# A change to a kernel

A Trainium2 kernel in Tile. Each change is traced through the code before it is run; then its result is given, and at the end why.

## The inputs

From the reference program:

~~~python
kernel_name = 'mk_gnn_resnorm_d1_gnn_r8_14d9f1'
_drawn_inputs = setup_inputs
def setup_inputs(seed: int=0):
    np.random.seed(seed)
    _w = jnp.asarray
    def _rec_inputs():
        import jax
        import jax.numpy as jnp
        _gk = jax.random.key(seed)
        x = -0.0006008 + 1.001 * jax.random.normal(jax.random.fold_in(_gk, 1), (6250, 256), jnp.float32)
        src = jax.random.randint(jax.random.fold_in(_gk, 2), (100000,), 0, 6250, jnp.int32)
        dst = jax.random.randint(jax.random.fold_in(_gk, 3), (100000,), 0, 6250, jnp.int32)
        _o = jnp.argsort(dst, stable=True)
        src = src[_o]
        dst = dst[_o]
        return (x, src, dst)
    x, src, dst = _rec_inputs()
    def _L0_gnn_setup():
        import jax, jax.numpy as jnp
        import numpy as np
        N_NODES = 1250
        N_EDGES = 40000
        D = 256
        key = jax.random.key(seed)
        k1, k2, k3, k4, k5 = jax.random.split(key, 5)
        x = jax.random.normal(k1, (N_NODES, D), dtype=jnp.float32)
        src = jax.random.randint(k2, (N_EDGES,), 0, N_NODES, dtype=jnp.int32)
        dst = jax.random.randint(k3, (N_EDGES,), 0, N_NODES, dtype=jnp.int32)
        s = 1.0 / np.sqrt(D)
        theta_w = jax.random.uniform(k4, (D, D), jnp.float32, -s, s)
        theta_b = jnp.zeros((D,), jnp.float32)
        phi_w = jax.random.uniform(k5, (D, D), jnp.float32, -s, s)
        phi_b = jnp.zeros((D,), jnp.float32)
        return {'x': x, 'src': src, 'dst': dst, 'theta_w': theta_w, 'theta_b': theta_b, 'phi_w': phi_w, 'phi_b': phi_b}
    _L0_gnn_all = _L0_gnn_setup()
    _L0_gnn_in = {k: v for k, v in _L0_gnn_all.items() if k in ('theta_w', 'theta_b', 'phi_w', 'phi_b')}
    del _L0_gnn_all
    return {'x': x, 'src': src, 'dst': dst, 'L0_gnn_theta_w': _L0_gnn_in['theta_w'], 'L0_gnn_theta_b': _L0_gnn_in['theta_b'], 'L0_gnn_phi_w': _L0_gnn_in['phi_w'], 'L0_gnn_phi_b': _L0_gnn_in['phi_b']}
def setup_inputs(seed=0):
    import zlib
    import numpy as np
    out = dict(_drawn_inputs(seed))
    spreads = {'L0_gnn_theta_b': (0.0, 0.1), 'L0_gnn_phi_b': (0.0, 0.1)}
    factors = {}
    for name, (base, spread) in spreads.items():
        noise = np.random.default_rng([zlib.crc32(name.encode()), seed]).standard_normal(out[name].shape)
        drawn = base * np.exp(spread * noise) if base else spread * noise
        out[name] = jnp.asarray(drawn.astype(out[name].dtype))
    for name, factor in factors.items():
        out[name] = (out[name] * factor).astype(out[name].dtype)
    return out
~~~

## The kernel

This version passes the check below. Parts that the changes do not touch are left out, as marked.

~~~python
from contextlib import ExitStack
import concourse.bass as bass
import concourse.tile as tile
from concourse import mybir
from concourse._compat import with_exitstack
FP = mybir.dt.float32
I32 = mybir.dt.int32
I16 = mybir.dt.int16
BF = mybir.dt.bfloat16
HF = mybir.dt.float16
FR = mybir.dt.float32r
AF = mybir.ActivationFunctionType
ALU = mybir.AluOpType
AX = mybir.AxisListType
PSUM = bass.MemoryType.PSUM
DRAM = bass.MemoryType.DRAM
P = 128
BIG2 = 3.0e38
# ... lines 19 to 25 stand in the diff
TILES = 44
LIST = 257
WINDOW = 872
R = 36
ROWS = 127
KB = 3
SLOT = 512
DVE_HOTS = 1
SPREAD = 0.97
PAUSE = 160
CHOICE_R = 24
WORD = 1 << 13
TABLE_BITS = 10
SLOT_BITS = 9
P_BITS = 7
# ... lines 41 to 44 left out
X_AHEAD = 4
# ... lines 46 to 48 left out
LEAD = 2
STEPS_BITS = 3
OWN_LIST = 316
LIST_CHUNK = 256
LIST_GROUPS = (LIST + STEPS - 1) // STEPS
# ... lines 54 to 63 left out
PARTS = 2
# ... lines 65 to 76 left out
def load_chunks(queue, t, dst, steps, total):
    queue.dma_start(t[1 : P - 1, :], flat(dst, steps - 1, [[steps, P - 2], [1, steps + 2]]))
    queue.dma_start(t[0:1, 1:], flat(dst, 0, [[steps, 1], [1, steps + 1]]))
    first = (P - 1) * steps - 1
    n = min(total - first, steps + 2)
    queue.dma_start(t[P - 1 : P, :n], flat(dst, first, [[steps, 1], [1, n]]))
def sort_edges(nc, pool, psum, src, dst, src_sorted, dst_sorted, ident):
# ... lines 84 to 98 left out
    first = keys[0].bitcast(I32)
    nc.vector.tensor_scalar(d, d, ID_BITS, KEY_OFFSET, op0=ALU.logical_shift_left, op1=ALU.bitwise_or)
    nc.vector.tensor_tensor(first, d, s, op=ALU.bitwise_or)
    at = 0
# ... lines 103 to 107 left out
        at = 1 - at
# ... lines 109 to 114 left out
        at = 1 - at
    flips = pool.tile([P, width], I32, name="sort_flips")
    for k in range(1, SORT_BITS + 1):
# ... lines 118 to 124 left out
        if (1 << j) >= width:
            transpose()
            while (1 << j) >= width:
# ... lines 128 to 130 left out
        while j >= 0:
# ... lines 132 to 138 left out
def general_path(tc, x, theta_w, pick, bias_terms, out, b_rows, src_list, dst_list, ident, n_edges):
    nc = tc.nc
    N, D = x.shape
# ... lines 142 to 146 left out
    KC = D // P
    x_main = x[: P * Q, :].rearrange("(p q) d -> p q d", q=Q)
    out_main = out[: P * Q, :].rearrange("(p q) d -> p q d", q=Q)
    with ExitStack() as ctx:
        const = ctx.enter_context(tc.tile_pool(name="g_const", bufs=1))
        dram = ctx.enter_context(tc.tile_pool(name="g_dram", bufs=1, space=DRAM))
        work = ctx.enter_context(tc.tile_pool(name="g_work", bufs=2))
        gathered = ctx.enter_context(tc.tile_pool(name="g_gathered", bufs=2))
        psum = ctx.enter_context(tc.tile_pool(name="g_psum", bufs=2, space=PSUM))
        ps_place = ctx.enter_context(tc.tile_pool(name="g_ps_place", bufs=1, space=PSUM))
        maxima = dram.tile([P * T, D], FP, name="g_maxima")
# ... lines 158 to 193 left out
        offset = const.tile([P, NT], FP, name="g_offset")
# ... lines 195 to 198 left out
        first = const.tile([P, 1], FP, name="g_first")
        nc.vector.tensor_copy(first, chunk[:, 0:1])
        nc.vector.memset(first[0:1, :], -1.0)
        low = const.tile([P, NT], FP, name="g_low")
        nc.vector.tensor_scalar(low, offset, -1.0, first, op0=ALU.mult, op1=ALU.add)
# ... lines 204 to 243 left out
        for i, c in enumerate((chunk[:, T - 1 : T], chunk[:, 0:1])):
# ... lines 245 to 255 left out
        for t0 in range(0, T, GENERAL_STEPS):
            g = gathered.tile([P, GENERAL_STEPS, D], FP, name="g_g")
            for i in range(GENERAL_STEPS):
                t = t0 + i
                nc.gpsimd.indirect_dma_start(
                    out=g[:, i, :],
                    out_offset=None,
                    in_=b_rows,
                    in_offset=bass.IndirectOffsetOnAxis(ap=src_i[:, t : t + 1], axis=0),
                )
            for i in range(GENERAL_STEPS):
                t = t0 + i
                if last is not None:
# ... lines 269 to 272 left out
            nc.sync.dma_start(maxima_t[:, t0 : t0 + GENERAL_STEPS, :], g)
# ... lines 274 to 276 left out
        tails = work.tile([P, KC, P], FP, name="g_tails", bufs=1)
        nc.vector.tensor_copy(tails, ps)
        capped = work.tile([P, KC, P], FP, name="g_capped", bufs=1)
        def capped_tails(to, i, n):
            caps_i = carry_caps[:, i : i + 1, :n].to_broadcast([P, KC, n])
            nc.vector.tensor_tensor(to, tails[:, :, :n], caps_i, op=ALU.min)
        for i in range(7):
            s = 1 << i
            capped_tails(capped[:, :, : P - s], i, P - s)
            nc.vector.tensor_tensor(tails[:, :, s:], tails[:, :, s:], capped[:, :, : P - s], op=ALU.max)
        capped_tails(capped[:, :, 1:], 7, P - 1)
        nc.vector.memset(capped[:, :, 0:1], -BIG2)
        carry = psum.tile([P, KC, P], FP, name="g_ps")
        for k in range(KC):
            nc.tensor.transpose(carry[:, k, :], capped[:, k, :], ident)
        heads = work.tile([P, D], FP, name="g_heads", bufs=1)
        at_heads = bass.IndirectOffsetOnAxis(ap=head_i[:, 0:1], axis=0)
        nc.gpsimd.indirect_dma_start(out=heads, out_offset=None, in_=maxima, in_offset=at_heads)
        nc.vector.tensor_tensor(heads, heads, carry.rearrange("p k n -> p (k n)"), op=ALU.max)
        nc.gpsimd.indirect_dma_start(out=maxima, out_offset=at_heads, in_=heads, in_offset=None)
# ... lines 297 to 348 left out
def gnn_kernel(ctx: ExitStack, tc: tile.TileContext, x, src, dst, theta_w, theta_b, phi_w, phi_b, out):
    nc = tc.nc
    N, D = x.shape
    E = src.shape[0]
    T = -(-E // P)
    KC = D // P
# ... lines 355 to 359 left out
    T1 = FIRST_STEPS
    TR = TILES * R
    SLOT_ROWS = (KB - 1) * P + ROWS
    NS = -(-N // SLOT_ROWS)
    CW = 1024
    CHUNKS = [(at, min(CW, OWN - at)) for at in range(0, OWN, CW)]
    EDGES = 1 << SORT_BITS
    NONE_1 = P * T1
    slot_code = lambda i: i + i // SLOT_ROWS * (SLOT - SLOT_ROWS)
    assert D == 2 * P and LEFT1 > 0 and OWN % 512 == 0 and TILES < 64 and P * T1 < E and WINDOW < E
    assert (P - 1) * T + 1 < E <= P * T and N < ID_MASK and P * T <= EDGES and E + 8 * P <= EDGES
    assert SLOT * NS <= slot_code(WORD - 1) < 1 << 15 and N < WORD and WORD << TABLE_BITS == 1 << 23 and SLOT == 1 << SLOT_BITS and P == 1 << P_BITS and SLOT_ROWS < SLOT and KB == 3 and ROWS == P - 1 and WINDOW <= 8 * P and OWN_LIST * P < 1 << 20
    BATCH_S = 2
    assert STEPS == 1 << STEPS_BITS and 3 * BATCH_S * CHOICE_R * TILES // 2 + TR <= 6 * WINDOW and LIST_CHUNK + 1 == LIST and LIST_CHUNK % STEPS == 0 and 3 * (BACK + LIST_CHUNK) <= WINDOW and BACK == R - 2 and CARRY_GROUPS * STEPS >= BACK and BACK + LIST_CHUNK <= OWN_LIST and R == 36 and CHOICE_R == 24 and OWN_LIST <= 512 and 1536 < TR <= 1536 + OWN_LIST
    const = ctx.enter_context(tc.tile_pool(name="const", bufs=1))
    dram = ctx.enter_context(tc.tile_pool(name="dram", bufs=1, space=DRAM))
    body = ctx.enter_context(ExitStack())
    ps_misc = body.enter_context(tc.tile_pool(name="ps_misc", bufs=2, space=PSUM))
    b_rows = dram.tile([N, D], FP, name="b_rows")
# ... lines 379 to 384 stand in the diff
    chosen_rows = dram.tile([NS, OWN], HF, name="chosen_rows")
    maxima_1t = maxima_1[: P * T1, :].rearrange("(p t) d -> p t d", t=T1)
    maxima_2t = maxima_2[1 : 1 + P * LIST_CHUNK, :].rearrange("(g p t) d -> g p t d", p=P, t=STEPS)
    carried_2t = maxima_2[1 + P * LIST_CHUNK :, :].rearrange("(p o) d -> p o d", o=1)
    LAST = (1, Q1, 1)
    def shares(width):
        main = ((1, Q1), (2, TILES))
        return [LAST] + [(part, j, min(width, n - j)) for part, n in main for j in range(0, n, width)]
    def node_rows(t, part, j0, n):
        if (part, j0, n) == LAST:
            return t[P * Q1 : N1, :].rearrange("p (o d) -> p o d", o=1)
        base, tiles = (0, Q1) if part == 1 else (N1, TILES)
        return flat(t, (base + j0) * D, [[tiles * D, P], [D, n], [1, D]])
    def present(t, part, j0, n):
        return t[: LEFT1 if (part, j0, n) == LAST else P, :n, :]
# ... lines 400 to 409 left out
    def behind_in_order(one, name, reason):
        after = mybir.DependencyInfo(mybir.DependencyClass.NoSync, mybir.DependencyReason.DATA)
        tc.add_manual_dep(one.ins, name, after, reason=reason)
    def in_turn(one):
        if latest[0] is not None:
            behind_in_order(one, latest[0], "GpSimd's order")
        latest[0] = one.ins.name
    def indirect(out, in_, in_offset=None, out_offset=None):
        in_turn(nc.gpsimd.indirect_dma_start(out=out, out_offset=out_offset, in_=in_, in_offset=in_offset))
        return latest[0]
    used = []
    held = [False]
    def gather(to, table, offsets, wait_for=None):
        one = nc.gpsimd.indirect_dma_start(
            out=to, out_offset=None, in_=table, in_offset=bass.IndirectOffsetOnAxis(ap=offsets, axis=0)
        )
        in_turn(one)
        if wait_for is not None:
            after = mybir.DependencyInfo(mybir.DependencyClass.Sync, mybir.DependencyReason.DATA)
            tc.add_manual_dep(one.ins, wait_for, after, reason="rows that are used")
        issued = latest[0]
# ... lines 431 to 438 stand in the diff
        in_turn(iota(pause, 1, 0, 0))
    src_1 = const.tile([P, T1], I32, name="src_1")
    nc.sync.dma_start(src_1, flat(src, 0, [[T1, P], [1, T1]]))
    gathered = body.enter_context(tc.tile_pool(name="gathered", bufs=RING))
    groups = [(t0, min(STEPS, T1 - t0)) for t0 in range(0, T1, STEPS)]
    of_x = range(X_GROUPS)
# ... lines 445 to 455 stand in the diff
    search = early.enter_context(tc.tile_pool(name="search", bufs=1))
    ids = search.tile([P, T + 2], FP, name="ids")
    starts = search.tile([P, P], FP, name="starts")
    ident = const.tile([P, P], FP, name="ident")
    in_turn(nc.gpsimd.memset(ident, 0.0))
    in_turn(
        nc.gpsimd.affine_select(
            out=ident,
            in_=ident,
            compare_op=ALU.not_equal,
            fill=1.0,
            base=0,
            pattern=[[-1, P]],
            channel_multiplier=1,
# ... lines 470 to 474 left out
    gather_group(of_x[0], x, 0, EARLY_STEPS)
    dst_1 = search.tile([P, T1 + 2], I32, name="dst_1")
# ... lines 477 to 481 left out
    load_chunks(nc.scalar, dst_1, dst, T1, E)
# ... lines 483 to 487 left out
    def add_up(per_partition, to):
        ps = misc()[0:1, 0:1]
        nc.tensor.matmul(ps, per_partition, ones, start=True, stop=True)
        nc.vector.tensor_copy(to, ps)
# ... lines 492 to 507 left out
    tables = body.enter_context(ExitStack())
    index = tables.enter_context(tc.tile_pool(name="index", bufs=1, side="right"))
# ... lines 510 to 512 left out
    def search_edges():
# ... lines 514 to 521 left out
        one = nc.vector.tensor_tensor(descents, dst_i[:, : T + 1], dst_i[:, 1:], op=ALU.is_gt)
        behind_in_order(one, found.ins.name, "search ahead of the edges' order")
        nc.vector.tensor_reduce(n_descents, descents, AX.X, ALU.add)
        cut = 2 * D
        for i, (a, b, n) in enumerate(((cut, T + 2, T), (0, cut, cut))):
            pp = misc()
            search_product[0] = nc.tensor.matmul(pp[:, : b - a], hot0, ids[:, a:b], start=True, stop=True).ins.name
# ... lines 529 to 533 left out
        one = nc.vector.tensor_scalar(window, counts[:, 0:1], float(E - WINDOW), None, op0=ALU.min)
        nc.vector.tensor_scalar(bad[:, 0:1], end, float(WINDOW), None, op0=ALU.is_lt)
        window_found[0] = one.ins.name
# ... lines 537 to 540 left out
    gather_group(of_x[0], x, EARLY_STEPS)
    ids_1 = const.tile([P, T1 + 3], FP, name="ids_1")
    one = nc.vector.tensor_copy(ids_1[:, : T1 + 2], dst_1)
    behind_in_order(one, window_found[0], "search ahead of the first part")
    early.close()
    for i in of_x[1:]:
        gather_group(i, x)
    iota(ids_1[:, T1 + 2 :], 0, 0, T1)
    start, chunk, after = ids_1[:, T1 + 2 :], ids_1[:, 1 : T1 + 1], ids_1[:, T1 + 1 : T1 + 2]
    caps_1 = const.tile([P, T1], FP, name="caps_1")
    nc.vector.tensor_tensor(caps_1, chunk, ids_1[:, :T1], op=ALU.is_equal)
    nc.vector.tensor_scalar(caps_1, caps_1, 0.5, BIG2, op0=ALU.subtract, op1=ALU.mult)
    last = {1: None, 2: None}
    latest_part = [None]
    latest_product = [None]
    list_done = [None]
    ahead_of_run = [None]
    latest_run = [None]
    pinned = [False]
    def run_steps(part, g, ks, caps, t0, gathers=(), carry_row=None):
        for k in ks:
            t = t0 + k if part == 1 else LIST_CHUNK - 1 - t0 - k
            if last[part] is not None:
                if t < 0:
                    one = nc.vector.tensor_tensor(g[:, k, :], last[part], carry_row, op=ALU.max)
                else:
                    one = nc.vector.scalar_tensor_tensor(
                        g[:, k, :], last[part], caps[:, t : t + 1], g[:, k, :], op0=ALU.min, op1=ALU.max
# ... lines 569 to 587 stand in the diff
    bias_terms = const.tile([P, D], FR, name="bias_terms")
    pick = const.tile([P, P], FR, name="pick")
    with (
        tc.tile_pool(name="prep", bufs=1) as prep,
        tc.tile_pool(name="x_in", bufs=X_AHEAD) as x_in,
        tc.tile_pool(name="b_out", bufs=2) as b_out,
        tc.tile_pool(name="ps_t", bufs=3, space=PSUM) as ps_t,
        tc.tile_pool(name="ps_b", bufs=3, space=PSUM) as ps_b,
    ):
        w_in = prep.tile([P, 2, KC, D], FP, name="w_in")
        for i, w in enumerate((phi_w, theta_w)):
            nc.sync.dma_start(w_in[:, i], w.rearrange("(c p) k -> p c k", p=P))
        biases = prep.tile([P, 2, D], FP, name="biases")
        nc.vector.tensor_sub(w_in[:, 0], w_in[:, 0], w_in[:, 1])
        for i in range(2):
            for c in range(KC):
# ... lines 604 to 607 left out
                if i == 1:
                    behind_in_order(weights_made, window_found[0], "search ahead of theta")
        def bias_and_pads():
            for i, b in enumerate((theta_b, phi_b)):
# ... lines 612 to 616 left out
            behind_in_order(one, weights_made.ins.name, "weights ahead of the bias")
# ... lines 618 to 631 left out
            behind_in_order(one, weights_made.ins.name, "weights ahead of the bias")
            nc.vector.tensor_copy(pick, pick_one.to_broadcast([P, P]))
        def x_transposed(rows):
            w = rows.shape[1]
            ps = ps_t.tile([P, 2, KC, P], FP, name="ps_xt")
            for h in range(w):
                for k in range(KC):
                    one = nc.tensor.transpose(ps[:, h, k, :], rows[:, h, k * P : (k + 1) * P], ident)
                    behind_in_order(one, search_product[0], "search ahead of B")
            x_t = prep.tile([P, 2, KC, P], FP, name="x_t", bufs=3)
            nc.scalar.copy(x_t[:, :w], ps[:, :w])
            return x_t
        def b_of(to, rows, kept=None):
            n = rows.shape[1]
            x_t = x_transposed(rows)
            if kept is not None:
                nc.sync.dma_start(kept, x_t[:, :n].rearrange("p h k n -> p (h k n)"))
            ps = ps_b.tile([P, 2, D], FP, name="ps_b")
            for h in range(n):
                for k in range(KC):
                    nc.tensor.matmul(
                        ps[:, h, :], x_t[:, h, k, :], weights[:, k, 0, :], start=(k == 0), stop=(k == KC - 1)
                    )
            nc.scalar.copy(to, ps[:, :n, :])
        def x_group(i):
# ... lines 657 to 662 stand in the diff
            n = share[2]
            x_q = x_in.tile([P, 4, D], FP, name="x_q")
            if share == LAST:
                nc.vector.memset(x_q[:, 0, :], 0.0)
            x_loaded = nc.sync.dma_start(present(x_q, *share), node_rows(x, *share)).ins.name
            b_sb = b_out.tile([P, 4, D], FP, name="b_sb")
            for i in range(0, n, 2):
                w = min(2, n - i)
                at = (share[1] + i) * KC * P
                kept = x_columns[:, at : at + w * KC * P] if share[0] == 2 else None
                b_of(b_sb[:, i : i + w, :], x_q[:, i : i + w, :], kept)
            nc.scalar.dma_start(node_rows(b_rows, *share), present(b_sb, *share))
        for i in of_x:
            x_group(i)
    acc_pool = body.enter_context(tc.tile_pool(name="accs", bufs=1))
    acc = acc_pool.tile([P, KC, OWN], FP, name="acc")
    fetch = body.enter_context(ExitStack())
    ps_fetch = fetch.enter_context(tc.tile_pool(name="ps_fetch", bufs=3, space=PSUM))
# ... lines 681 to 683 left out
    offset = const.tile([P, NT1], FP, name="offset")
    iota(offset[:, :Q1], 1, 0, 0)
    nc.vector.memset(offset[:, Q1:], 0.0)
    first = const.tile([P, 1], FP, name="first")
    nc.vector.tensor_copy(first, chunk[:, 0:1])
    nc.vector.memset(first[0:1, :], -1.0)
    low = const.tile([P, NT1], FP, name="low")
    nc.vector.tensor_scalar(low, offset, -1.0, first, op0=ALU.mult, op1=ALU.add)
# ... lines 692 to 705 left out
    def node_place(j):
        cols = columns[:, j // Q1, :]
        hot = work.tile([P, P], FP, name="hot_1")
        nc.vector.tensor_scalar(hot, cols, low[:, j : j + 1], None, op0=ALU.is_ge)
        nc.vector.scalar_tensor_tensor(hot, cols, high[:, j : j + 1], hot, op0=ALU.is_lt, op1=ALU.mult)
        yield
        pp = misc()
        one = nc.tensor.matmul(pp[:, : T1 + 2], hot, ids_1[:, 1:], start=True, stop=True)
        if latest_product[0] is not None:
            behind_in_order(one, latest_product[0], "slots ahead of the places")
        for i in range(2):
            junk = work.tile([P, T1], BF, name="junk_1")
            nc.scalar.activation(
                junk, pp[:, :T1], AF.Sign, bias=upper[:, i, j : j + 1], scale=-1.0, accum_out=signs[:, i, j : j + 1]
            )
        nc.scalar.copy(origin[:, j : j + 1], pp[:, T1 + 1 : T1 + 2])
        yield
    def last_or_none(to, last_place, has, none):
        nc.vector.scalar_tensor_tensor(last_place, last_place, float(-none), has, op0=ALU.add, op1=ALU.mult)
        nc.vector.tensor_scalar(last_place, last_place, float(none), float(none), op0=ALU.add, op1=ALU.min)
        nc.vector.tensor_scalar(to, last_place, 0.0, None, op0=ALU.max)
    def places_1():
# ... lines 728 to 730 left out
        nc.vector.tensor_scalar(place, signs[:, 0, :], 0.5, 0.5 * T1 - 1.0, op0=ALU.mult, op1=ALU.add)
        nc.vector.tensor_tensor(place, place, origin, op=ALU.add)
        last_or_none(place_1, place, has, NONE_1)
    def chunk_heads():
        scratch = work.tile([P, T1], FP, name="scratch", bufs=1)
# ... lines 736 to 742 left out
        rows = work.tile([P, 2, P], FP, name="capped", bufs=1)
        for i, c in enumerate((chunk[:, T1 - 1 : T1], chunk[:, 0:1])):
# ... lines 745 to 751 left out
    def tails_1():
        tails = work.tile([P, KC, P], FP, name="tails", bufs=1)
        ps = misc().rearrange("p (a n) -> p a n", n=P)
        for k in range(KC):
            nc.tensor.transpose(ps[:, k, :], last[1][:, k * P : (k + 1) * P], ident)
        for k in range(KC):
            nc.vector.tensor_tensor_scan(tails[:, k, :], carry_caps[:, 0, :], ps[:, k, :], -BIG2, ALU.min, ALU.max)
        capped = work.tile([P, KC, P], FP, name="capped", bufs=1)
        caps = carry_caps[:, 1:2, 1:].to_broadcast([P, KC, P - 1])
        nc.vector.tensor_tensor(capped[:, :, 1:], tails[:, :, : P - 1], caps, op=ALU.min)
        nc.vector.memset(capped[:, :, 0:1], -BIG2)
        return capped
    def heads_1(capped):
        carry = misc()
        for k in range(KC):
            one = nc.tensor.transpose(carry[:, k * P : (k + 1) * P], capped[:, k, :], ident)
# ... lines 768 to 774 stand in the diff
        yield
        one = nc.vector.tensor_tensor(heads, heads, carried, op=ALU.max)
        behind_in_order(one, latest[0], "rows that are there")
        yield
        indirect(maxima_1, heads, out_offset=at_heads)
    def table(name, dtype=FP):
        return index.tile([P, TR], dtype, name=name)
    by_rank = "p (r j) -> p r j"
    by_node = "p (j r) -> p j r"
    words, work_1, work_2, order = (table(n) for n in ("words", "work_1", "work_2", "order"))
    word = words.bitcast(I32)
    node_part = index.tile([P, TILES, 1], FP, name="node_part")
    nc.gpsimd.iota(
        node_part, pattern=[[1 << 14, TILES], [0, 1]], base=0, channel_multiplier=0, allow_small_or_imprecise_dtypes=True
    )
    behind_in_order(iota(order, 1, 1, 0), windows_fetched[0], "runs ahead of the ranks")
    padded, unused = table("padded", I16), table("unused", I16)
    wide = index.tile([P, 3 * WINDOW], FP, name="wide")
    def wide_i16(at, shape):
        n = shape[1] if len(shape) == 2 else shape[1] * shape[2]
        part = wide.bitcast(I16)[:, at : at + n]
        return part if len(shape) == 2 else part.rearrange("p (s n) -> p s n", s=shape[1])
    chosen = index.tile([P, NS, TILES], FP, name="chosen")
    at = index.tile([P, BATCH_S, 1, TILES], I16, name="at")
    nc.vector.memset(unused[:, CHOICE_R * TILES :], 1)
    def floor_of(to, value, divisor):
        nc.vector.tensor_scalar(
            to, value, 1.0 / divisor, -(divisor - 1) / (2.0 * divisor), op0=ALU.mult, op1=ALU.add
        )
        nc.vector.tensor_scalar(to, to, MAGIC, MAGIC, op0=ALU.add, op1=ALU.subtract)
    def fill_table():
# ... lines 806 to 816 left out
        same = w_2
# ... lines 818 to 825 left out
        nc.vector.tensor_tensor(distance, w_3, same, op=ALU.subtract)
        nc.vector.tensor_scalar(source, src_w, float(1 << 23), None, op0=ALU.add)
        one = nc.vector.scalar_tensor_tensor(
            words[:, TR - W :], distance, float(WORD), source, op0=ALU.mult, op1=ALU.add
        )
        behind_in_order(nc.vector.memset(raw, LOWEST), one.ins.name, "edge table ahead of a slot's rows")
# ... lines 832 to 840 left out
        slot = work_1
# ... lines 842 to 854 left out
    def choice(s0):
# ... lines 856 to 864 left out
        least = lambda to, a, b: nc.vector.tensor_tensor(to, a, b, op=ALU.min)
# ... lines 866 to 872 left out
        kept = in_slot.rearrange("p s (r j) -> p s r j", r=CHOICE_R)
        first = unused[:, all_ranks].rearrange("p (s r j) -> p s r j", s=1, r=CHOICE_R)
        for to, of in ((first, slice(0, 1)), (kept[:, 1:n], slice(1, n))) if s0 == 0 else ((kept[:, :n], slice(0, n)),):
            nc.vector.tensor_tensor(
                to, kept[:, of], at[:, of].to_broadcast([P, of.stop - of.start, CHOICE_R, W]), op=ALU.not_equal
            )
        for i in range(1 if s0 == 0 else 0, n):
            one = nc.vector.tensor_tensor(unused[:, all_ranks], unused[:, all_ranks], in_slot[:, i, :], op=ALU.mult)
        ahead_of_run[0] = one.ins.name
# ... lines 882 to 891 left out
    def slot_terms(s):
        first, left, n = s * SLOT_ROWS, rows_in(s), blocks_in(s)
        whole = n - 1
        rest = left % P
        pieces = []
        if whole:
            pieces.append((raw[:, :whole, :], flat(b_rows, first * D, [[D, P], [P * D, whole], [1, D]])))
        if left < SLOT_ROWS:
            pieces.append((raw[rest : rest + 1, whole, :], maxima_2[0:1, :]))
        even = rest // 16 * 16
        for a, b in ((0, even), (even, rest)):
            if b > a:
                pieces.append((raw[a:b, whole, :], flat(b_rows, (first + whole * P + a) * D, [[D, b - a], [1, D]])))
        for to, rows in pieces:
            one = nc.sync.dma_start(to, rows)
            if s == 0:
                behind_in_order(one, x_loaded, "x ahead of a slot's rows")
        yield
        terms = terms_of[s] = slots.tile([P, PARTS, KB, D], FR, name="terms")
        nc.scalar.copy(terms[:, 0, :n], raw[:, :n])
        one = nc.vector.tensor_tensor(terms[:, 1, :n], raw[:, :n], terms[:, 0, :n].bitcast(FP), op=ALU.subtract)
        if s == 0:
            behind_in_order(one, ahead_of_run[0], "choice ahead of the slots")
        yield
    terms_ahead = [None]
    def slot_halves(s, c):
        if c == 0 and s == 0:
            for _ in slot_terms(s):
                pass
        if c == ROWS_AT and s + 1 < NS:
            terms_ahead[0] = slot_terms(s + 1)
            next(terms_ahead[0])
        if c == TERMS_AT and s + 1 < NS:
            next(terms_ahead[0])
        hot = hots_of.pop((s, c), None)
        if hot is None:
            hot = make_hots(s, c)
        terms, blocks = terms_of[s], blocks_in(s)
        begin, wide_of = CHUNKS[c]
        for h in range(KC):
            ps = ps_fetch.tile([P, CW], FP, name="ps_f")
            ps = ps[:, :wide_of]
            n = blocks * PARTS
            for i in range(n):
                b, part = divmod(i, PARTS)
                for w in range(0, wide_of, 512):
                    one = nc.tensor.matmul(
                        ps[:, w : w + 512],
                        terms[:, part, b, h * P : (h + 1) * P],
# ... lines 941 to 944 left out
            latest_product[0] = one.ins.name
            if h == 0 and parts:
                hots_of[parts[0]] = make_hots(*parts[0])
            to = acc[:, h, begin : begin + wide_of]
            if s == 0:
                nc.scalar.copy(to, ps)
            else:
                one = nc.vector.tensor_tensor(to, to, ps, op=ALU.max)
                latest_part[0] = one.ins.name
                if list_done[0] is not None:
                    behind_in_order(one, list_done[0], "list ahead of the last slot")
                elif pinned[0]:
                    behind_in_order(one, used[-1], "VectorE's order")
            yield
# ... lines 959 to 961 left out
        want = slots.tile([P, CW], HF, name="want", bufs=WANTS)
        begin, wide_of = CHUNKS[c]
        want = want[:, :wide_of]
        nc.sync.dma_start(want, flat(chosen_rows, s * OWN + begin, [[0, P], [1, wide_of]]))
        hot = slots.tile([P, KB, CW], FR, name="hot")
        hot = hot[:, :, :wide_of]
# ... lines 968 to 978 left out
    list_src = const.tile([P, LIST_CHUNK], I32, name="list_src")
# ... lines 980 to 982 left out
    before = const.tile([P, 1], FP, name="before")
# ... lines 984 to 990 left out
    def sums_product(counts, tri):
        ps = misc()
        one = nc.tensor.matmul(ps[:, :P], counts, tri, start=True, stop=True)
        behind_in_order(one, latest_product[0], "slots ahead of the sums")
        nc.tensor.matmul(ps[:, P : P + 1], tri, n_list, start=True, stop=True)
        return ps
    def list_chunks(ps):
# ... lines 998 to 1001 left out
        iota(chunk_0, 0, -BACK, LIST_CHUNK)
# ... lines 1003 to 1019 left out
        nc.vector.tensor_scalar(bad[:, 7:8], ends[:, 3:4], float(BACK + LIST_CHUNK), None, op0=ALU.is_lt)
        nc.vector.tensor_scalar(bad[:, 8:9], upper_end[:, P - 1 :], float(P * LIST_CHUNK), None, op0=ALU.is_gt)
    def list_places():
# ... lines 1023 to 1027 left out
        floor_of(chunk_of, place_f, LIST_CHUNK)
        nc.vector.tensor_scalar(place_f, up_to[:, :TILES], before, None, op0=ALU.add)
        nc.vector.scalar_tensor_tensor(
            place_f, chunk_of, -float(LIST_CHUNK), place_f, op0=ALU.mult, op1=ALU.add
# ... lines 1032 to 1038 left out
        nc.vector.tensor_scalar(apart, place_f, 0.0, float(1 - STEPS), op0=ALU.is_lt, op1=ALU.mult)
        nc.vector.tensor_scalar(apart, apart, float(STEPS), None, op0=ALU.add)
        nc.vector.tensor_scalar(place_f, place_f, -1.0, -1.0, op0=ALU.max, op1=ALU.mult)
        nc.vector.tensor_scalar(step, place_f, float(LIST_CHUNK - 1), 0.0, op0=ALU.add, op1=ALU.max)
        nc.vector.tensor_scalar(group, step, STEPS_BITS, None, op0=ALU.logical_shift_right)
        nc.vector.scalar_tensor_tensor(place_f, group, float((P - 1) * STEPS), step, op0=ALU.mult, op1=ALU.add)
# ... lines 1045 to 1048 left out
    def list_pieces():
# ... lines 1050 to 1060 left out
        yield
# ... lines 1062 to 1073 left out
        yield
        moves = word
        for i in range((TR - 1).bit_length()):
# ... lines 1077 to 1089 left out
            ahead_of_run[0] = one.ins.name
            yield
        done = done[:, :OWN_LIST]
        owner = work.tile([P, 1], I32, name="owner", bufs=1)
        nc.gpsimd.iota(owner, pattern=[[0, 1]], base=0, channel_multiplier=1 << 20)
        one = nc.vector.scalar_tensor_tensor(
            done, done, (1 << 20) - 1, owner.to_broadcast([P, OWN_LIST]), op0=ALU.bitwise_and, op1=ALU.bitwise_or
        )
        ahead_of_run[0] = one.ins.name
        nc.sync.dma_start(flat(list_words, OWN_LIST, [[OWN_LIST, P], [1, OWN_LIST]]), done)
        yield
        n_run = BACK + LIST_CHUNK
        edge, mask = wide[:, :n_run], moves[:, :n_run]
        iota(edge, 1, 0, 0)
        list_edges, second, third = (dst_w[:, i * n_run : (i + 1) * n_run] for i in range(3))
        for i, to in enumerate((list_edges, second, third)):
            gather_run(to, list_words, run_start[:, i : i + 1])
        yield
        for i, to in enumerate((second, third)):
# ... lines 1109 to 1115 stand in the diff
        nc.vector.tensor_scalar(list_node, list_edges, 14, (1 << 13) - 1, op0=ALU.logical_shift_right, op1=ALU.bitwise_and)
        nodes = edge
        nc.vector.tensor_copy(nodes, list_node)
        caps = caps_2[:, : LIST_CHUNK - 1]
        nc.vector.tensor_tensor(caps, nodes[:, BACK : n_run - 1], nodes[:, BACK + 1 :], op=ALU.is_equal)
        nc.vector.tensor_scalar(caps, caps, 0.5, BIG2, op0=ALU.subtract, op1=ALU.mult)
        yield
    def list_carry():
        nodes = wide[:, : BACK + LIST_CHUNK]
        same = work.tile([P, BACK], FP, name="same_node", bufs=1)
        n_same = work.tile([P, 3], FP, name="n_same", bufs=1)
        nc.vector.tensor_scalar(
            same, nodes[:, :BACK], nodes[:, BACK : BACK + 1], None, op0=ALU.is_equal, op1=ALU.add, accum_out=n_same[:, 0:1]
        )
        step = work.tile([P, 1], I32, name="carry_step", bufs=1)
# ... lines 1131 to 1133 left out
        nc.vector.scalar_tensor_tensor(
            n_same[:, 1:2], group, float((P - 1) * STEPS), step, op0=ALU.mult, op1=ALU.add
        )
        chunk_1 = work.tile([P, 1], FP, name="chunk_1", bufs=1)
        iota(chunk_1, 0, 1 - STEPS, STEPS)
# ... lines 1139 to 1142 left out
    def gather_2(g, t0, a, b):
        for k in range(a, b):
            t = LIST_CHUNK - 1 - t0 - k
            gather(g[:, k, :], b_rows, list_src[:, t : t + 1], hold(k))
    def gather_carry():
        carry_row = work.tile([P, D], FP, name="heads", bufs=1)
        gather(carry_row, maxima_2[: 1 + CARRY_GROUPS * STEPS * P, :], carry_at)
        return carry_row
    x_tiles, m_tiles = {}, {}
    def rows_of(part, j0, n, ps_tile):
        share = part, j0, n
        at = j0 % STEPS if part == 2 else 0
        if at == 0:
            x_tiles[part] = x_ring.tile([P, STEPS, D], FP, name="x_f")
            rows = x_ring.tile([P, STEPS, D], FP, name="x_f") if part == 1 else gathered.tile([P, STEPS, D], FP, name="g")
            m_tiles[part] = rows
        x_f = x_tiles[part][:, at : at + n, :]
# ... lines 1160 to 1162 left out
        m = m_tiles[part][:, at : at + n, :]
        maxima, places = (maxima_1, place_1) if part == 1 else (maxima_2, place_2)
        for k in range(n):
            gather(m[:, k, :], maxima, places[:, j0 + k : j0 + k + 1])
        totals = work.tile([P, STEPS], FP, name="totals", bufs=4)
        def piece(k):
            w = min(2, n - k)
            if part == 2:
                j = j0 + k
                if j % 4 == 0:
                    x_tiles[0] = kept_ring.tile([P, 4 * KC, P], FP, name="kept")
# ... lines 1174 to 1183 left out
            yield
# ... lines 1185 to 1193 left out
            if part == 2:
# ... lines 1195 to 1201 left out
            for i in range(k, k + w):
                y = x_f[:, i, :]
                one = nc.vector.scalar_tensor_tensor(
                    y, m[:, i, :], 0.0, y, op0=ALU.max, op1=ALU.add, accum_out=totals[:, i : i + 1]
                )
                used.append(one.ins.name)
            yield
        return [piece(k) for k in range(0, n, 2)], normalise(part, j0, n, x_f, totals)
    def normalise(part, j0, n, x_f, totals):
        shared = part == 2 and j0 >= TILES - 2 * STEPS
        r = work.tile([P, 5, STEPS], FP, name="r", bufs=4)
        mean, var, root, inv, step = (r[:, k, :n] for k in range(5))
        if part == 2 and j0 + n == TILES:
# ... lines 1215 to 1221 left out
            yield
            nc.scalar.activation(x_f[:, 0, :], x_f[:, 0, :], AF.Identity, bias=mean[:, 0:1], scale=inv[:, 0:1])
            nc.vector.tensor_scalar(x_f[:, 1, :], x_f[:, 1, :], inv[:, 1:2], mean[:, 1:2], op0=ALU.mult, op1=ALU.add)
            nc.scalar.dma_start(node_rows(out, part, j0, n), present(x_f, part, j0, n))
            return
        nc.vector.tensor_scalar(mean, totals[:, :n], -1.0 / D, None, op0=ALU.mult)
        for k in range(n):
# ... lines 1229 to 1232 left out
            if k % 2 and k + 1 < n:
                yield
# ... lines 1235 to 1237 left out
        yield
        for k in range(n):
# ... lines 1240 to 1247 left out
            if k % 2 and k + 1 < n:
                yield
        share = part, j0, n
        nc.sync.dma_start(node_rows(out, *share), present(x_f, *share))
    class Shares:
        def __init__(self, ps_tile):
            self.ps_tile, self.begun, self.norms = ps_tile, None, []
        def step(self):
            if self.begun is not None:
                piece, norm = self.begun
                next(piece)
                self.begun = None
                if norm is not None:
                    self.norms.append(norm)
                    return
            for _ in range(2):
                if self.norms and next(self.norms[0], self) is self:
                    self.norms.pop(0)
        def add(self, *share, between=lambda: None):
            pieces, norm = rows_of(*share, self.ps_tile)
            for i, piece in enumerate(pieces):
                next(piece)
                self.step()
                self.begun = piece, norm if i == len(pieces) - 1 else None
                between()
        def finish(self):
            while self.begun is not None or self.norms:
                self.step()
    parts = [(s, c) for s in range(NS) for c in range(len(CHUNKS))]
    groups_1 = list(range(X_GROUPS, len(groups)))
    todo = list(range(NT1))
    searched = [None]
    begun = [None]
    halves_of = len(parts) * 2
    halves_left = [halves_of]
    def fetch_half():
        if begun[0] is None:
            begun[0] = slot_halves(*parts.pop(0))
            next(begun[0])
        else:
            next(begun[0])
            begun[0] = None
        halves_left[0] -= 1
    def fetch_parts(n):
        for _ in range(min(2 * n, halves_left[0])):
# ... lines 1293 to 1312 stand in the diff
        if todo:
            searched[0] = node_place(todo.pop(0))
            next(searched[0])
    fill_table()
    for s0 in range(0, NS, BATCH_S):
        choice(s0)
        wanted(s0)
# ... lines 1320 to 1328 stand in the diff
        if i == 14:
            dve_hots[0] = DVE_HOTS
            fetch_parts(AHEAD_OF_RUNS - 1)
        elif i == 13:
            held[0] = True
            fetch_parts(AHEAD_OF_RUNS)
        elif i % 2 == 0:
            next_group_1(1)
        else:
            fetch_parts(1)
    list_carry()
# ... lines 1340 to 1353 stand in the diff
            for _ in range(LEAD):
                yield
            for piece in pieces:
                for _ in piece:
                    yield
            yield from norm
    early_shares = first_shares()
    lists = []
    def list_steps(i, k):
        if i >= 0:
            run_steps(2, lists[i], range(k, k + 2), caps_2, i * STEPS)
    def list_store(i):
        if i >= 0:
            nc.sync.dma_start(maxima_2t[i], lists[i])
    def halves_until(steps):
        done = max(steps, 0) / (SPREAD * LIST_CHUNK)
# ... lines 1370 to 1376 stand in the diff
        g = gathered.tile([P, STEPS, D], FP, name="g")
        lists.append(g)
# ... lines 1379 to 1384 stand in the diff
            list_places()
            n_bad = const.tile([P, 1], FP, name="n_bad")
# ... lines 1387 to 1393 stand in the diff
            list_steps(i, k)
            nc.sync.dma_start(maxima_2t[i, :, k : k + 2, :], lists[i][:, k : k + 2, :])
            halves_until(i * STEPS + k + 2)
            if i == LIST_GROUPS - 2 and k < STEPS - 2:
                fetch_half()
    left = LIST - (LIST_GROUPS - 1) * STEPS
    run(2, lists[-1], left, caps_2, (LIST_GROUPS - 1) * STEPS, carried_2t, (), carry_row)
    list_done[0] = latest_run[0]
    while halves_left[0] > 2 * (len(CHUNKS) - 1):
        fetch_half()
    for _ in early_shares:
        pass
    widths = [STEPS] * 3 + [4, 4, 4, 4, 2, 2]
    assert sum(widths) == TILES
    last_shares = [(2, sum(widths[:i]), n) for i, n in enumerate(widths)]
    assert widths[0] * P == CW
    given, halves_of_tile = [0], []
    def by_turns():
# ... lines 1412 to 1415 left out
            both = ps_fetch.tile([P, CW], FP, name="ps_f")
            halves_of_tile.extend([both[:, : 2 * D], both[:, 2 * D :]])
        return halves_of_tile.pop(0)
    at_end = Shares(by_turns)
    at_end.add(*last_shares[0], between=lambda: fetch_parts(1))
    fetch_parts(len(CHUNKS))
    assert not parts
    fetch.close()
    ps_end = body.enter_context(tc.tile_pool(name="ps_end", bufs=6, space=PSUM))
# ... lines 1425 to 1428 left out
    body.close()
    n_over = nc.values_load(flags[0:1, 0:1])
    with tc.If(n_over > 0):
        with (
            tc.tile_pool(name="sort", bufs=1) as sort,
            tc.tile_pool(name="ps_sort", bufs=2, space=PSUM) as ps_sort,
        ):
            sort_edges(nc, sort, ps_sort, src, dst, src_list, dst_list, ident)
        general_path(tc, x, theta_w, pick, bias_terms, out, b_rows, src_list, dst_list, ident, E)
_INS = ["x", "src", "dst", "L0_gnn_theta_w", "L0_gnn_theta_b", "L0_gnn_phi_w", "L0_gnn_phi_b"]
def kernel(**inputs):
    import numpy as np
    import concourse.bacc as bacc
    from concourse.bass_utils import run_bass_kernel_spmd
    nc = bacc.Bacc("TRN2", target_bir_lowering=False, num_devices=1)
    arrays, args = {}, []
    for name in _INS:
        a = np.ascontiguousarray(inputs[name])
        arrays[f"in_{name}_dram"] = a
        args.append(
            nc.dram_tensor(f"in_{name}_dram", a.shape, mybir.dt.from_np(a.dtype), kind="ExternalInput").ap()
        )
    args.append(nc.dram_tensor("out_0_dram", inputs["x"].shape, FP, kind="ExternalOutput").ap())
# ... lines 1452 to 1455 left out
~~~

## The check

Each version is built for the chip and then run in the instruction-level simulator with its race detector on. The run must end, and the outputs must be finite and agree with the reference within bounds. A version can fail by a data race, a semaphore race, a deadlock, NaN or inf, wrong values, a read of memory that it has not written, or a refusal by the build. The simulator fills memory that was never written with NaN and refuses most reads of bytes that still belong to an earlier tile. Tile gives a tile its slot at its first write; tiles of one tag take their slots in the order in which the code first writes them, while other ready work may be reordered; a deadlock over slots is found when the kernel is built.

## Change 1, to the kernel above

~~~diff
--- before.py
+++ after.py
@@ -19,7 +19,11 @@
 EPS = 1e-5
 STEPS = 8
 AHEAD_OF_RUNS = 3
-EARLY_SHARES = 10
+PIECE = 4
+EARLY_SHARES = 24
+HEADS_AT = (18, 20, 22)
+FIRST_OVER = 0.5
+FIRST_GROUPS = 3
 RING = 5
 FIRST_STEPS = 81
 X_GROUPS = 2
@@ -379,6 +383,8 @@
     x_columns = dram.tile([P, TILES * KC * P], FP, name="x_columns")
     maxima_1 = dram.tile([P * T1 + 1, D], FP, name="maxima_1")
     maxima_2 = dram.tile([P * LIST + 1, D], FP, name="maxima_2")
+    rows_1 = dram.tile([P * T1, D], FP, name="rows_1")
+    rows_1t = rows_1.rearrange("(p t) d -> p t d", t=T1)
     src_list = dram.tile([EDGES], I32, name="src_list")
     dst_list = dram.tile([EDGES], I32, name="dst_list")
     list_words = dram.tile([(P + 4) * OWN_LIST], I32, name="list_words")
@@ -431,8 +437,9 @@
         if held[0]:
             in_turn(iota(pause, 1, 0, 0))
         return issued
+    used_2 = []
     def hold(k):
-        return used[-2] if held[0] and k % 2 == 0 else None
+        return used_2[-2] if len(used_2) > 1 and k % 2 == 0 else None
     def gather_run(to, table, offsets):
         n, total = to.shape[1], table.shape[0]
         indirect(to, flat(table, 0, [[total, 1], [1, total]]), bass.IndirectOffsetOnAxis(ap=offsets, axis=1))
@@ -445,11 +452,16 @@
     ring_tiles = {}
     def gather_group(i, table, a=0, b=STEPS):
         t0, n = groups[i]
-        if i not in ring_tiles:
-            ring_tiles[i] = gathered.tile([P, STEPS, D], FP, name="g")
-        return [
-            gather(ring_tiles[i][:, k, :], table, src_1[:, t0 + k : t0 + k + 1], hold(k)) for k in range(a, min(b, n))
-        ]
+        if i in of_x and i in ring_tiles:
+            to = ring_tiles[i]
+        else:
+            to = gathered.tile([P, STEPS, D], FP, name="g")
+        for k in range(a, min(b, n)):
+            gather(to[:, k, :], table, src_1[:, t0 + k : t0 + k + 1])
+        if i in of_x:
+            ring_tiles[i] = to
+        else:
+            nc.sync.dma_start(rows_1t[:, t0 : t0 + n, :], to[:, :n, :])
     first_node = const.tile([P, 1], FP, name="first_node")
     columns = const.tile([P, 2, P], FP, name="columns")
     early = body.enter_context(ExitStack())
@@ -569,19 +581,32 @@
                     )
                 if k < len(gathers):
                     behind_in_order(one, gathers[k], "rows that are there")
-                if part == 1 and k == 0 and ahead_of_run[0] is not None:
-                    behind_in_order(one, ahead_of_run[0], "choice and list ahead of the first part")
                 if pinned[0] and latest_part[0] is not None:
                     behind_in_order(one, latest_part[0], "VectorE's order")
                 used.append(one.ins.name)
-                latest_run[0] = one.ins.name
+                if part == 2:
+                    used_2.append(one.ins.name)
+                    latest_run[0] = one.ins.name
             last[part] = g[:, k, :]
     def run(part, g, n, caps, t0, to, gathers=(), carry_row=None):
         run_steps(part, g, range(n), caps, t0, gathers, carry_row)
         nc.sync.dma_start(to, g[:, :n, :])
-    def run_1(i, gathers=()):
-        t0, n = groups[i]
-        run(1, ring_tiles[i], n, caps_1, t0, maxima_1t[:, t0 : t0 + n, :], gathers)
+    def first_part():
+        pieces = [(t0, min(PIECE, T1 - t0)) for t0 in range(0, T1, PIECE)]
+        tiles = {}
+        def load(i):
+            if i < len(pieces):
+                t0, n = pieces[i]
+                tiles[i] = rows_ring.tile([P, PIECE, D], FP, name="rows_g")
+                nc.sync.dma_start(tiles[i][:, :n, :], rows_1t[:, t0 : t0 + n, :])
+        load(0)
+        for i, (t0, n) in enumerate(pieces):
+            load(i + 1)
+            for k in range(n):
+                run_steps(1, tiles[i], range(k, k + 1), caps_1, t0)
+                if k == n - 1:
+                    nc.sync.dma_start(maxima_1t[:, t0 : t0 + n, :], tiles[i][:, :n, :])
+                yield
     work = body.enter_context(tc.tile_pool(name="work", bufs=2))
     slots = body.enter_context(tc.tile_pool(name="slots", bufs=2))
     weights = const.tile([P, KC, 2, D], FP, name="weights")
@@ -657,6 +682,7 @@
             for q in range(0, STEPS, 2):
                 rows = ring_tiles[i][:, q : q + 2, :]
                 b_of(rows, rows)
+            nc.sync.dma_start(rows_1t[:, i * STEPS : (i + 1) * STEPS, :], ring_tiles[i])
         for number, share in enumerate(shares(4)):
             if number == X_AHEAD:
                 bias_and_pads()
@@ -768,7 +794,7 @@
             behind_in_order(one, latest_product[0], "slots ahead of the heads")
         carried = work.tile([P, D], FP, name="carried", bufs=1)
         nc.scalar.copy(carried, carry[:, :D])
-        heads = work.tile([P, D], FP, name="heads", bufs=1)
+        heads = work.tile([P, KC, P], FP, name="tails", bufs=1).rearrange("p k n -> p (k n)")
         at_heads = bass.IndirectOffsetOnAxis(ap=head_i[:, 0:1], axis=0)
         indirect(heads, maxima_1, in_offset=at_heads)
         in_turn(iota(pause, 1, 0, 0))
@@ -1109,7 +1135,7 @@
             nc.vector.tensor_scalar(mask, edge, ends[:, i + 1 : i + 2], None, op0=ALU.is_ge)
             one = nc.vector.copy_predicated(list_edges, mask, to)
             if i == 0:
-                behind_in_order(one, latest_run[0], "runs that are there")
+                behind_in_order(one, latest_part[0], "runs that are there")
         nc.vector.tensor_scalar(list_src, list_edges[:, BACK:], WORD - 1, None, op0=ALU.bitwise_and)
         nc.vector.tensor_scalar(list_src, list_src, N - 1, None, op0=ALU.min)
         list_node = list_edges
@@ -1293,20 +1319,8 @@
             fetch_half()
     def next_group_1(n):
         if groups_1:
-            i = groups_1.pop(0)
-            if held[0]:
-                g_last, (t0, n_last) = ring_tiles[i - 1], groups[i - 1]
-                for k in range(0, STEPS, 2):
-                    run_steps(1, g_last, range(k, k + 2), caps_1, t0)
-                    gather_group(i, b_rows, k, k + 2)
-                    if k % 4 == 2 and n > k // 4:
-                        fetch_parts(1)
-                nc.sync.dma_start(maxima_1t[:, t0 : t0 + STEPS, :], g_last)
-            else:
-                gathers = gather_group(i, b_rows)
-                if i > X_GROUPS:
-                    run_1(i - 1, gathers)
-                fetch_parts(n)
+            gather_group(groups_1.pop(0), b_rows)
+            fetch_parts(n)
         if searched[0] is not None:
             next(searched[0])
             searched[0] = None
@@ -1320,9 +1334,7 @@
         if s0 == TERMS_BEHIND * BATCH_S:
             fetch_parts(1)
     fetch_parts(2)
-    for i in of_x:
-        run_1(i)
-    for _ in range(2):
+    for _ in range(FIRST_GROUPS):
         next_group_1(0)
     chunk_heads()
     for i, _ in enumerate(list_pieces()):
@@ -1340,14 +1352,22 @@
     tables.close()
     x_ring = body.enter_context(tc.tile_pool(name="x_ring", bufs=X_RING, side="right"))
     kept_ring = body.enter_context(tc.tile_pool(name="kept_ring", bufs=3, side="right"))
+    rows_ring = body.enter_context(tc.tile_pool(name="rows_ring", bufs=2, side="right"))
     while groups_1 or todo or searched[0] is not None:
-        next_group_1(2)
-    run_1(len(groups) - 1)
+        next_group_1(1)
     places_1()
-    capped = tails_1()
     halves_ahead = halves_left[0] - 2 * LAST_CHUNKS
     pinned[0] = True
-    heads = heads_1(capped)
+    first_steps, first_done = first_part(), [0]
+    def first_until(steps):
+        while first_done[0] < min(T1, steps * T1 / (FIRST_OVER * LIST_CHUNK)):
+            first_done[0] += 1
+            next(first_steps, None)
+    def heads_of():
+        for _ in first_steps:
+            pass
+        yield from heads_1(tails_1())
+    heads = heads_of()
     def first_shares():
         for share in (LAST, (1, 0, Q1)):
             pieces, norm = rows_of(*share, misc)
@@ -1370,7 +1390,7 @@
         while halves_left[0] > max(2 * LAST_CHUNKS, 2 * LAST_CHUNKS + halves_ahead * (1.0 - done)):
             fetch_half()
     for i in range(LIST_GROUPS):
-        if i in (2, 5, 8):
+        if i in HEADS_AT:
             next(heads, None)
         if i == CARRY_AT:
             carry_row = gather_carry()
@@ -1379,6 +1399,7 @@
         for k in range(0, STEPS, 2):
             list_steps(i - LEAD, k)
             gather_2(g, i * STEPS, k, min(k + 2, LIST_CHUNK - i * STEPS))
+            first_until((i - LEAD) * STEPS + k + 2)
             halves_until((i - LEAD) * STEPS + k + 2)
         list_store(i - LEAD)
         if i == LIST_GROUPS - 4:
@@ -1387,7 +1408,8 @@
             nc.vector.tensor_reduce(n_bad, bad, AX.X, ALU.add)
             add_up(n_bad, flags)
         if i >= EARLY_SHARES:
-            next(early_shares, None)
+            for _ in range(2):
+                next(early_shares, None)
     next(heads, None)
     for i in range(LIST_GROUPS - LEAD, LIST_GROUPS - 1):
         for k in range(0, STEPS, 2):
~~~

### Trace

1. The diff in order.
 - Constants: `PIECE = 4`, `EARLY_SHARES = 24`, `HEADS_AT`, `FIRST_OVER`, `FIRST_GROUPS`.
 - A new DRAM tile `rows_1` [P*T1, D] and its view `rows_1t`.
 - `hold` now reads `used_2`.
 - `gather_group` takes a fresh tile of tag "g" for groups outside `of_x` and stores it to `rows_1t`.
 - `run_steps` drops one order edge and sets `latest_run` for part 2 only.
 - `run_1` goes; `first_part` arrives, with tag "rows_g".
 - `x_group` stores to `rows_1t`.
 - `heads` moves to tag "tails".
 - `list_pieces` orders behind `latest_part`.
 - `next_group_1` only gathers; three groups go early.
 - A pool `rows_ring` (2 buffers) opens on the right; `first_until` and `heads_of` drive the first part inside the list loop; shares advance twice per trip from trip 24.

2. Who writes `rows_1` before it is read? T1 = 81, so `groups` has 11 entries: t0 = 0, 8, ..., 80, the last with n = 1. Groups 0 and 1 are stored by `x_group` after `b_of(rows, rows)` has covered q = 0, 2, 4, 6, so all 8 columns hold B. Groups 2 to 10 go through `gather_group`: k = 0..n-1 written, then `to[:, :n, :]` stored; group 10 writes and stores one column only. The loop `while groups_1 or todo ...` ends only with `groups_1` empty, before `first_part` is called. All 81 columns exist, and the loads are reads of the same DRAM tile, so the dependence is tracked.

3. Ring "g". For `of_x[0]` the first call allocates, the second finds `ring_tiles[0]`. The tile of each of groups 2 to 10 has the gathers as writers and one store as reader, so its slot frees without any vector step. Nothing printed still reads `ring_tiles` beyond groups 0 and 1.

4. `first_part` by hand. Pieces: t0 = 0, 4, ..., 80, which is 21, the last with n = 1. The first `next` does load(0), load(1), then step 0, where `last[1]` is None, so nothing is issued and `last[1]` becomes column 0. At piece 1 load(2) is written before step (1,0) in the code, yet tile 2 needs tile 0's slot, and tile 0's column 3 is `last[1]`, read by step (1,0). Is that a cycle? The release waits for all accessors: tile 0's store and step (1,0). Step (1,0) needs load(1), step (0,3) and the edge to `latest_part[0]`, all earlier in the code. No instruction stands between load(2) and step (1,0) in one `next`, so nothing step (1,0) needs can depend on load(2). load(2) is a DMA from the sync queue and step (1,0) is on VectorE. The load goes out late, and no cycle forms. The last trip: load(21) does nothing, step (20,0) runs, the store covers t = 80.

5. Does `caps_1` index correctly? `t = t0 + k` with t0 the piece's start and k below 4, so t runs 0..80, and the maxima land in `maxima_1t[:, t0 : t0 + n]`. Same recurrence as before.

6. Pace. `first_until((i - 2) * 8 + k + 2)` passes non-positive values for i = 0, 1. At i = 2, k = 0: 2 * 81 / 128 = 1.27, so two steps. At i = 17, k = 6: 128 steps give 81. At i = 18 `next(heads)` drains the generator, whose last store was already issued, and enters `heads_1(tails_1())`, which reads `last[1]` = tile 20's column 0, still live as the release waits for all accessors.

7. Empty lists. With `pinned[0]` True, a half does `behind_in_order(one, used[-1], ...)`; no first-part step has now run before pinning. Can `used` be empty there? At done = 0 the threshold of `halves_until` equals `halves_left`, so no half is taken for i = 0, 1. At i = 2, k = 0, `list_steps(0, 0)` appends one entry for k = 1, and `first_until` one more, before `halves_until(2)`. `used` is non-empty.

8. `hold`: `len(used_2) > 1` guards. After the first pair `used_2` has one entry, so None; after the next pair [-2] is a real vector step, earlier in the code. The edge is a Sync one and points backward.

9. `latest_part[0]` in `list_pieces`: could it be None? It is set by a half with s ≥ 1. N = 6250, SLOT_ROWS = 383, so NS = 17. `OWN` is not printed; at TILES * P = 5632 columns a slot has 6 chunks. Parts fetched before the predicated copy: 2 after the choices, six even trips with groups left (9 - 3 = 6), six odd trips, 3 and 2 at trips 13 and 14: 19 or more. Slot 1 begins after 6, so the name exists. The data edge from `gather_run` to the copy is Tile's own.

10. Tag "tails", one buffer: `tails` is last read by the `capped` op; `heads` is first written by the gather after that, and freed by the scatter. It is [P, 256] FP after the rearrange, the same 1024 bytes. `carry_row` keeps "heads" alone, so it cannot wait for the scatter.

11. Heads order. i = 18 gathers from `maxima_1` after all its stores; i = 20 takes the max; i = 22 scatters; reads by shares begin at i = 24. The Trainium skill's DMA page says a DMA reading what an earlier one wrote needs that one's semaphore; these are accesses of one tracked DRAM tile, so Tile places that wait. The edge of the max to `latest[0]` names a GpSimd instruction already in the code. GpSimd stalls at the i = 18 gather only on vector steps that need gathers of i ≤ 17.

12. PSUM. `tails_1` and `heads_1` each take one `misc()` tile, evacuated at once, before shares start at 24 and `add_up` at 29. Shares run one piece after another, so two buffers suffice on the printed lines.

13. Early shares: 9 trips of two, then `for _ in early_shares` drains. Each `next` on `early_shares` has a default, and the drain is a `for`, so no StopIteration escapes there.

14. Space. `rows_ring` adds 2 * 4 * 1024 = 8 KiB on the right, opened after `tables.close()`. The closed tables held at least 4 * 6336 + 2 * 3168 + 10464 + 2992 bytes, about 44 KiB. `kept_ring` is 12 KiB; `X_RING` is not printed, and with 4 buffers the right side is 52 KiB. The left total cannot be formed, so this stays an open risk.

15. Weighing. Rows are written before they are read, indices match, lists are non-empty, and every order edge points backward. The riskiest new access is load(i+1) taking the slot whose last column step (i,0) reads; the release after all accessors closes it. The remaining doubt is SBUF space. The forecast is a pass.

Verdict before the run: it passes the check (chance of passing: 77 in 100).

### Result

The version passed the check. It also gave the right result on a Trainium2 chip.

## Why change 1 passed

A near version deadlocked:

~~~text
DeadlockException: Deadlock detected!
Tile kept_6615 (needed by I-6616, InstDMACopy from kernel.py::1201) is waiting for a slot of tag 'kept' (without tag= or offset=, a tile's tag is its name) of pool 'kept_ring' (bufs=3); all of that tag's slots are held by kept_6409, kept_6460, kept_6573.
Tile heads_4313 (needed by I-4316, InstDMACopy from kernel.py::424) is waiting for a slot of tag 'heads' (without tag= or offset=, a tile's tag is its name) of pool 'work' (bufs=1); all of that tag's slots are held by heads_3138.
[cut]
~~~

From that version to this one:

~~~diff
--- before.py
+++ after.py
@@ -795,5 +795,5 @@
         carried = work.tile([P, D], FP, name="carried", bufs=1)
         nc.scalar.copy(carried, carry[:, :D])
-        heads = work.tile([P, D], FP, name="heads", bufs=1)
+        heads = work.tile([P, KC, P], FP, name="tails", bufs=1).rearrange("p k n -> p (k n)")
         at_heads = bass.IndirectOffsetOnAxis(ap=head_i[:, 0:1], axis=0)
         indirect(heads, maxima_1, in_offset=at_heads)
~~~

The easiest break is the slot for `heads`. `gather_carry` takes `carry_row` from `work` under `name="heads", bufs=1`. Its last reader is the `t < 0` step in `run(2, lists[-1], left, ...)`, after the list loop.

`HEADS_AT = (18, 20, 22)` now places the heads' gather inside that loop. In the near version it had the tag "heads" too. `kernel.py::424` falls, by counting lines, on the call in `indirect`, so `heads_4313` is the heads' tile and `heads_3138` is likely `carry_row`; `CARRY_AT` is not printed, but the lower number fits a gather before trip 18.

The cycle: the heads' gather waits for `carry_row`'s last read. That read needs the list rows gathered after trip 18. `in_turn` puts those gathers behind the waiting one. The `kept` line is likely downstream.

`name="tails"` breaks this. The only earlier holder is last read by the `capped` operation in `tails_1`, issued before the gather, which needs no later GpSimd instruction.

Before the change `if i in (2, 5, 8)` likely finished the scatter before `carry_row` was first written. The rule, one slot held until its last reader, with GpSimd in code order, comes from the code and the message. The chip result was right too.

The trace in hindsight. Step 10 decided it: `heads` shares a slot only with `tails`, last read just before the gather. It closes the risk but names the opposite direction: "so it cannot wait for the scatter". That statement holds, yet the danger in the near version was the heads' gather waiting for `carry_row`'s last read at the end of the list. Step 11's remark on GpSimd's stall at trip 18 came near this. Recounted: 11 groups, 21 pieces, 81 steps by trip 17, 20 parts, nine share trips, at least 45136 bytes of tables. Steps 9 and 14 lean on the unprinted `OWN` and `X_RING`; the result settles the open doubt about SBUF space in step 14.

To carry over. When a change moves a gather later in a loop, check whether its one-buffer tag is by then held by a tile whose last reader needs gathers that order edges, such as those of `in_turn`, put behind it.
